# Two graph edge convolutions, then an edge-attention layer, over node tables

A Trainium2 kernel in Tile, and a series of changes to it. Each change is traced through the code, then its result is given.

The kernel first computes node tables and per-edge index data, then runs two edge convolutions and one attention layer over chunks of `TPC` = 8 tiles of 128 edges. Per chunk, indirect DMAs on the GpSimd queue gather node rows, the Tensor engine multiplies one-hot matrices to expand and sum rows, and the Vector and Scalar engines do the elementwise work. The attention layer gathers chunks into runs of up to `G` = 8, transposes their logits into PSUM and finds segment maxima by a forward and a backward scan, with the neighbour flags of `nbs_d` and `nbe_d` closing each segment. Tiles rotate in tagged pools, and dependencies recorded per tile order engines and DMAs. Chunks that do not fit a window of nodes are handled by loops whose trip counts are loaded at run time.

## The inputs

The reference program's inputs, by name, type and shape:

~~~text
x: float32 [6250, 128]
src: int32 [200000]
dst: int32 [200000]
edge_attr_4: float32 [200000, 4]
L0_gnn_t_emb: float32 [512]
L0_gnn_c1_w1: float32 [260, 128]
L0_gnn_c1_b1: float32 [128]
L0_gnn_c1_g: float32 [128]
L0_gnn_c1_bt: float32 [128]
L0_gnn_c1_w2: float32 [128, 128]
L0_gnn_c1_b2: float32 [128]
L0_gnn_c2_w1: float32 [260, 128]
L0_gnn_c2_b1: float32 [128]
L0_gnn_c2_g: float32 [128]
L0_gnn_c2_bt: float32 [128]
L0_gnn_c2_w2: float32 [128, 128]
L0_gnn_c2_b2: float32 [128]
L0_gnn_tm_w: float32 [512, 128]
L0_gnn_tm_b: float32 [128]
L0_gnn_n1_g: float32 [128]
L0_gnn_n1_b: float32 [128]
L0_gnn_n2_g: float32 [128]
L0_gnn_n2_b: float32 [128]
L0_gnn_qw: float32 [128, 128]
L0_gnn_qb: float32 [128]
L0_gnn_kw: float32 [128, 128]
L0_gnn_kb: float32 [128]
L0_gnn_vw: float32 [128, 128]
L0_gnn_vb: float32 [128]
L0_gnn_ew: float32 [4, 8]
L0_gnn_eb: float32 [8]
L0_gnn_ow: float32 [128, 128]
L0_gnn_ob: float32 [128]
L0_gnn_an_g: float32 [128]
L0_gnn_an_b: float32 [128]
~~~

## The kernel

This version passes the check below. Parts that the changes do not touch are left out, as marked.

~~~python
from contextlib import ExitStack
import concourse.bass as bass
import concourse.tile as tile
from concourse import mybir, bass_isa
from concourse.masks import make_identity
from concourse._compat import with_exitstack
FP = mybir.dt.float32
BF = mybir.dt.bfloat16
I32 = mybir.dt.int32
AF = mybir.ActivationFunctionType
ALU = mybir.AluOpType
AX = mybir.AxisListType
DVE = mybir.EngineType.DVE
SP = mybir.EngineType.SP
ORDERED = (DVE, SP, mybir.EngineType.Activation, mybir.EngineType.PE)
STOP = object()
PSUM = bass.MemoryType.PSUM
DRAM = bass.MemoryType.DRAM
P = 128
D = 128
H = 8
HD = 16
NT = 1
CH = NT * P
TPC = 8
EPC = TPC * P
G = 8
GC = 2
BN = 4
LG = 2
WN = 112
SOON = 24
TAILS = [7, 7, 6, 5, 4, 3, 4]
BY_ACT = 60
KE = 5
KW = WN + KE
DB = D + H
PITCH = D + 4
VK = H * (HD + 1)
KV = 2 * D
EPS = 1e-5
BIG = 1e30
PAD_DST = 1 << 20
@with_exitstack
def kernel_body(ctx: ExitStack, tc: tile.TileContext, x, src, dst, eat, w, out):
    nc = tc.nc
    N = x.shape[0]
    EI = src.shape[1]
    NCH = -(-EI // TPC)
    EW = NCH * TPC
    NW = -(-N // P)
    FULL = N // P
    TAIL = N - FULL * P
    const = ctx.enter_context(tc.tile_pool(name="const", bufs=1))
    tab = ctx.enter_context(tc.tile_pool(name="tab", bufs=1))
    dram = ctx.enter_context(tc.tile_pool(name="dram", bufs=1, space=DRAM))
    gpc = ctx.enter_context(ExitStack())
    gp_conv = gpc.enter_context(tc.tile_pool(name="gpc", bufs=4))
    hpc = gpc.enter_context(tc.tile_pool(name="hpc", bufs=1))
    h0 = hpc.tile([P, NW, D], FP, name="h0")
    def by_chunk(t):
        return t.rearrange("p (c t) -> p c t", t=TPC)
    def by_quarter(op, n):
        q = -(-n // 4)
        for a in range(0, n, q):
            op(slice(a, min(a + q, n)))
    ident = const.tile([P, P], FP, name="ident")
    make_identity(nc, ident)
    iota_i = hpc.tile([P, P], I32, name="iota_i")
    nc.gpsimd.iota(iota_i, pattern=[[1, P]], base=0, channel_multiplier=0)
    iota_pi = const.tile([P, 1], I32, name="iota_pi")
    nc.gpsimd.iota(iota_pi, pattern=[[1, 1]], base=0, channel_multiplier=1)
    iota_j = const.tile([P, P], FP, name="iota_j")
    iota_p = const.tile([P, 1], FP, name="iota_p")
    eps_t = const.tile([P, 1], FP, name="eps_t")
# ... lines 76 to 78 left out
    minus_p = const.tile([P, 1], FP, name="minus_p")
    nc.vector.tensor_scalar(minus_p, iota_p, -1.0, None, ALU.mult)
    src_i = const.tile([P, EW], I32, name="src_i")
    wab = {i: hpc.tile([P, 2 * D], FP, name=f"wab_{i}") for i in (1, 2)}
    def load_wab(i):
        for j in range(2):
            nc.sync.dma_start(out=wab[i][:, j * D:(j + 1) * D], in_=w[f"c{i}_w1"][j * D:(j + 1) * D, :])
    def centre(pool, t, n):
        mean = pool.tile([P, 2 * H], FP, name="mean")
# ... lines 88 to 93 left out
    def load_row(queue, name):
        v = w[name]
        rows[name] = const.tile([P, D], FP, name=f"r_{name}")
        queue.dma_start(
            out=rows[name], in_=bass.AP(tensor=v.tensor, offset=v.offset, ap=[[0, P], [1, D]]))
    def attribute_rows(pool, i):
        t = pool.tile([5, D], FP, name="wcb")
        nc.sync.dma_start(out=t[0:4, :], in_=w[f"c{i}_w1"][2 * D:2 * D + 4, :])
        nc.sync.dma_start(out=t[4:5, :], in_=w[f"c{i}_b1"][None, :])
        return t
    flat = tab.tile([P, (NW + 1) * VK], FP, name="flat")
    U = flat[:, :(NW + 1) * PITCH].rearrange("p (w c) -> p w c", c=PITCH)
    T = flat.rearrange("p (w h c) -> p w h c", h=H, c=HD + 1)
    cnt = tab.tile([P, 2, NW], FP, name="cnt")
    M = tab.tile([P, NW + 1, H], FP, name="M")
    kf = tab.tile([P, 1], FP, name="kf")
    h2_d = dram.tile([NW * P, D], FP, name="h2_d")
    a_d = {i: dram.tile([(NW + 1) * P, D], FP, name=f"a_d{i}") for i in (1, 2, 3)}
    b_d = {i: dram.tile([NW * P, D], FP, name=f"b_d{i}") for i in (1, 2)}
    kv_d = dram.tile([NW * P, KV], FP, name="kv_d")
    wc_d = {i: dram.tile([KE, D], FP, name=f"wc_d{i}") for i in (1, 2)}
    web_d = dram.tile([KE, DB], FP, name="web_d")
    dwl_d = dram.tile([P, EW], FP, name="dwl_d")
    dmod_d = dram.tile([P, EW], FP, name="dmod_d")
    rel_d = dram.tile([EW, P], FP, name="rel_d")
    nbs_d = dram.tile([EW, P], BF, name="nbs_d")
    nbe_d = dram.tile([EW, P], BF, name="nbe_d")
    dm0 = const.tile([P, EW], BF, name="dm0")
    ef = const.tile([P, EW], BF, name="ef")
    mask = const.tile([P, 2, NCH], FP, name="mask")
    nm2 = const.tile([P, 2, NCH], FP, name="nm2")
    lo_i = const.tile([P, NCH], I32, name="lo_i")
    w0_i = const.tile([P, NCH], I32, name="w0_i")
    w0_f = const.tile([P, NCH], FP, name="w0_f")
    trips_i = const.tile([1, NCH], I32, name="trips_i")
    nout_i = const.tile([1, 1], I32, name="nout_i")
    NWD = max(0, (NW - 8) // BN * BN)
    fix_i = {i: const.tile([1, 2], I32, name=f"fix_i{i}") for i in (1, 3)}
    def by_node(table_d, wi, m):
        return table_d[wi * P:(wi + m) * P, :].rearrange("(w p) c -> p w c", p=P)
    def to_rows(t, d_, scale, ps, sb, k, queue):
        m = min(4 * P, EW - k)
        full = m // P
        for i in range(-(-m // P)):
            n = min(P, m - i * P)
            nc.tensor.transpose(ps[:n, i, :], t[:, k + i * P:k + i * P + n], ident)
        yield
        if full:
            nc.scalar.activation(sb[:, :full, :], ps[:, :full, :], AF.Copy, scale=scale)
        if n < P:
            nc.scalar.activation(sb[:n, i, :], ps[:n, i, :], AF.Copy, scale=scale)
        yield
        if full:
            queue.dma_start(
                out=d_[k:k + full * P, :].rearrange("(i q) p -> q i p", q=P), in_=sb[:, :full, :])
        if n < P:
            queue.dma_start(out=d_[k + i * P:k + m, :], in_=sb[:n, i, :])
        yield
    with tc.tile_pool(name="node0", bufs=1) as np_, tc.tile_pool(name="prep", bufs=1) as pp, \
            tc.tile_pool(name="rot", bufs=3) as rt, tc.tile_pool(name="rows", bufs=2) as rp, \
            tc.tile_pool(name="ps_t", bufs=3, space=PSUM) as pst, \
            tc.tile_pool(name="ps_o", bufs=4, space=PSUM) as pso:
        A = h0
        if TAIL:
            nc.vector.memset(A[:, FULL, :], 0.0)
        d_i = pp.tile([P, EW], I32, name="d_i")
        prev_i = pp.tile([P, EW], I32, name="prev_i")
        step = 8
        def load_x(a, eng):
            b = min(a + step, FULL)
            if b > a:
                eng.dma_start(out=A[:, a:b, :], in_=x[a * P:b * P, :].rearrange("(w p) c -> p w c", p=P))
# ... lines 166 to 189 left out
        zeros = np_.tile([P, D], FP, name="zeros")
# ... lines 191 to 193 left out
        st0 = np_.tile([P, 3, NW], FP, name="st0")
        keep = {}
        for a in range(0, NW, 4):
# ... lines 197 to 202 left out
            sq = rt.tile([P, 4, D], FP, name="sq0")
# ... lines 204 to 209 left out
            tp = pst.tile([P, 4, P], FP, name="tp")
            for i in range(m):
                nc.tensor.transpose(tp[:, i, :], A[:, a + i, :], ident)
            tT = np_.tile([P, 4, P], FP, name=f"tT{a}")
            nc.scalar.copy(tT[:, :m, :], tp[:, :m, :])
            o = pso.tile([P, 4, P], FP, name="o")
            for i in range(m):
                nc.tensor.matmul(o[:, i, :], lhsT=tT[:, i, :], rhs=wab[1][:, D:], start=True, stop=True)
            b = rt.tile([P, 4, D], FP, name="b0")
# ... lines 219 to 221 left out
        d_f = pp.tile([P, EW], FP, name="d_f")
        nc.vector.tensor_copy(d_f, d_i)
        red = pp.tile([P, 2, NCH], FP, name="red")
        redm = pp.tile([P, 2, NCH], FP, name="redm")
        tmp = pp.tile([P, EW], FP, name="tmp")
        not_first = pp.tile([P, 1], FP, name="not_first")
# ... lines 228 to 235 left out
        for a, (m, tT) in keep.items():
            o = pso.tile([P, 4, P], FP, name="o")
            for i in range(m):
                nc.tensor.matmul(o[:, i, :], lhsT=tT[:, i, :], rhs=wab[1][:, :D], start=True, stop=True)
            b = rt.tile([P, 4, D], FP, name="a0")
            nc.scalar.copy(b[:, :m, :], o[:, :m, :])
            last = nc.sync.dma_start(out=by_node(a_d[1], a, m), in_=b[:, :m, :])
        low = pp.tile([P, NCH], FP, name="low")
        nc.vector.tensor_scalar(low, redm[:, 0, :], -1.0, None, ALU.mult)
        good = pp.tile([P, NCH], FP, name="good")
        nc.vector.tensor_scalar(good, redm[:, 1, :], 0.5, None, ALU.is_lt)
        rel = pp.tile([P, EW], FP, name="rel")
        main = pp.tile([P, EW], FP, name="main")
        def over(t, c):
            return t[:, c, None].to_broadcast([P, c.stop - c.start, TPC])
        def relative(c):
            r, m = by_chunk(rel)[:, c, :], by_chunk(main)[:, c, :]
            nc.vector.tensor_tensor(r, by_chunk(d_f)[:, c, :], over(low, c), ALU.subtract)
            nc.vector.scalar_tensor_tensor(m, r, float(WN), over(good, c), ALU.is_lt, ALU.mult)
            nc.vector.scalar_tensor_tensor(r, r, 1.0, m, ALU.add, ALU.mult)
            nc.vector.tensor_scalar(r, r, 1.0, None, ALU.subtract)
        by_quarter(relative, NCH)
        for k in range(0, EW, 4 * P):
            for _ in to_rows(rel, rel_d, 1.0, pst.tile([P, 4, P], FP, name="tp"),
                             rp.tile([P, 4, P], FP, name="sb"), k, nc.scalar):
                pass
        nc.vector.tensor_copy(lo_i, low)
        nc.vector.tensor_scalar(w0_i, lo_i, 7, None, ALU.arith_shift_right)
        nc.vector.tensor_copy(w0_f, w0_i)
        lm_i = pp.tile([P, NCH], I32, name="lm_i")
        nc.vector.tensor_scalar(lm_i, lo_i, P - 1, None, ALU.bitwise_and)
        lm = pp.tile([P, NCH], FP, name="lm")
# ... lines 268 to 270 left out
        dm_i = pp.tile([P, EW], I32, name="dm_i")
        nc.vector.tensor_scalar(dm_i, d_i, P - 1, None, ALU.bitwise_and)
        nc.vector.tensor_copy(tmp, dm_i)
        by_quarter(lambda a: nc.vector.scalar_tensor_tensor(
            tmp[:, a], tmp[:, a], 1.0, main[:, a], ALU.add, ALU.mult), EW)
        nc.vector.tensor_scalar(dm0, tmp, 1.0, None, ALU.subtract)
    NPK = 3
    pk = [const.tile([P, DB], FP, name=f"pk{j}") for j in range(NPK)]
    for t in pk:
        nc.vector.memset(t, 0.0)
    temb = hpc.tile([P, D], FP, name="temb")
    squares = {n: const.tile([P, D], FP, name=f"w_{n}") for n in ("c1_w2", "c2_w2", "ow")}
    qkv_t = const.tile([P, 3, D], FP, name="qkv_t")
    def spread(i):
        sizes, n = (TAILS[::-1], G) if i == 3 else ([GC] + [1] * 4, GC)
        rest, out = NCH, []
        while rest:
            out.insert(0, min(rest, sizes.pop(0) if sizes else n))
            rest -= out[0]
        return out
# ... lines 291 to 317 left out
    at_i = {i: const.tile([1, max(len(plans[i]), 1)], I32, name=f"at_i{i}") for i in (1, 3)}
    for i in (1, 3):
        plans[i] = plan_batches(i)
    def deferred(dp, ps):
        def tiles(*names):
            return [dp.tile([P, EW], t, name=n) for n, t in names]
        i1, i2, f1, f2 = tiles(("i1", I32), ("i2", I32), ("f1", FP), ("f2", BF))
        def batches():
            later = dp.tile([1, NCH + 1], FP, name="later")
            zero = dp.tile([1, NCH], FP, name="zero")
# ... lines 328 to 333 left out
            for i in (1, 3):
# ... lines 335 to 338 left out
                row = dp.tile([1, NCH], FP, name="brow")
# ... lines 340 to 343 left out
                row2 = dp.tile([1, NCH], FP, name="brow2")
# ... lines 345 to 349 left out
        def to_mend():
            for i in (1, 3):
                t = dp.tile([1, 2], FP, name="mend")
                q = dp.tile([1, 1], I32, name="mend_i")
# ... lines 354 to 362 left out
        last = {i: dp.tile([1, 1], FP, name=f"last{i}") for i in (1, 3)}
        most = dp.tile([1, 1], FP, name="most")
        red = dp.tile([P, NCH], FP, name="redd")
        is_end = dp.tile([P, 2], FP, name="is_end")
        row = dp.tile([1, 4, NCH], FP, name="row")
        hi_i = dp.tile([1, NCH], I32, name="hi_i")
        def bank():
            return ps.tile([P, 4, P], FP, name="nd", tag="nd")
        def as_row(t, to):
            for k in range(0, NCH, P):
                n = min(P, NCH - k)
                tp = bank()
                nc.tensor.transpose(tp[:n, 0, :], t[:, k:k + n], ident)
                yield
                col = dp.tile([P, 1], FP, name="col")
                nc.vector.tensor_reduce(col[:n], tp[:n, 0, :], AX.X, ALU.max)
                yield
                tp = bank()
                nc.tensor.transpose(tp[:1, 0, :n], col[:n], ident[:n, :n])
                yield
                nc.vector.tensor_copy(to[:, k:k + n], tp[:1, 0, :n])
                yield
        def in_rows(t, d_):
            for k in range(0, EW, 4 * P):
                yield from to_rows(t, d_, -BIG, bank(), dp.tile([P, 4, P], BF, name="sbd"), k, nc.sync)
        def weights():
# ... lines 389 to 398 left out
            web = dp.tile([5, DB], FP, name="web")
# ... lines 400 to 416 left out
        def time():
            TD = w["t_emb"].shape[0]
            KT = TD // P
            te = dp.tile([P, KT], FP, name="te")
            nc.sync.dma_start(out=te, in_=w["t_emb"].rearrange("(k p) -> p k", p=P))
            tmw = dp.tile([P, KT, D], FP, name="tmw")
# ... lines 423 to 426 left out
            teb = dp.tile([P, KT, P], FP, name="teb")
# ... lines 428 to 440 left out
        yield
        nc.vector.memset(i2[0:1, 0:1], 0)
        if EI < EW:
            for t in (i1, i2):
                nc.vector.memset(t[:, EI:], PAD_DST)
        nc.sync.dma_start(out=i1[:, :EI], in_=dst)
        nc.sync.dma_start(out=i2[1:113, :EI], in_=dst[0:112, :])
        nc.sync.dma_start(out=i2[113:P, :EI], in_=dst[112:P - 1, :])
        nc.sync.dma_start(out=i2[0:1, 1:EI], in_=dst[P - 1:P, :EI - 1])
        nc.vector.tensor_scalar(is_end[:, 0:1], iota_p, 0.0, None, ALU.is_equal)
        nc.vector.tensor_scalar(is_end[:, 1:2], iota_p, float(P - 1), None, ALU.is_equal)
        yield
        by_quarter(lambda a: nc.vector.tensor_tensor(f1[:, a], i2[:, a], i1[:, a], ALU.not_equal), EW)
        nc.vector.tensor_scalar(by_chunk(f1)[:, :, 0], by_chunk(f1)[:, :, 0], is_end[:, 0:1], None, ALU.max)
        nc.vector.memset(i2[:, EI - 1:], PAD_DST)
        nc.sync.dma_start(out=i2[0:112, :EI], in_=dst[1:113, :])
        nc.sync.dma_start(out=i2[112:P - 1, :EI], in_=dst[113:P, :])
        nc.sync.dma_start(out=i2[P - 1:P, :EI - 1], in_=dst[0:1, 1:])
        yield
        yield from in_rows(f1, nbs_d)
        by_quarter(lambda a: nc.vector.tensor_tensor(f1[:, a], i2[:, a], i1[:, a], ALU.not_equal), EW)
        nc.vector.tensor_scalar(
            by_chunk(f1)[:, :, TPC - 1], by_chunk(f1)[:, :, TPC - 1], is_end[:, 1:2], None, ALU.max)
        yield
        nc.vector.tensor_copy(ef, f1)
        yield
        yield from in_rows(f1, nbe_d)
        nc.vector.tensor_copy(f1, i1)
        nc.vector.tensor_scalar(f2, dm0, 0.0, None, ALU.is_ge)
        yield
        by_quarter(lambda a: nc.vector.scalar_tensor_tensor(
            f2[:, a], f1[:, a], float(N), f2[:, a], ALU.is_lt, ALU.subtract), EW)
        yield
        nc.vector.tensor_reduce(red, by_chunk(f2), AX.X, ALU.max)
        yield
        yield from as_row(red, row[:, 0, :])
        by_quarter(lambda a: nc.vector.scalar_tensor_tensor(
            f1[:, a], f1[:, a], float(N), f1[:, a], ALU.is_lt, ALU.mult), EW)
        yield
        nc.vector.tensor_reduce(red, by_chunk(f1), AX.X, ALU.max)
        yield
        yield from as_row(red, row[:, 1, :])
        nc.vector.tensor_copy(hi_i, row[:, 1, :])
        nc.vector.tensor_scalar(hi_i, hi_i, 7, None, ALU.arith_shift_right)
        nc.vector.tensor_copy(row[:, 2, :], hi_i)
        nc.vector.tensor_tensor(row[:, 2, :], row[:, 2, :], w0_f[0:1, :], ALU.subtract)
        nc.vector.scalar_tensor_tensor(row[:, 2, :], row[:, 2, :], 1.0, row[:, 0, :], ALU.add, ALU.mult)
        nc.vector.tensor_copy(trips_i, row[:, 2, :])
        nc.vector.tensor_reduce(most, row[:, 2, :], AX.X, ALU.max)
        nc.vector.tensor_scalar(most, most, 0.5, float(NCH), ALU.is_gt, ALU.mult)
        nc.vector.tensor_scalar(nout_i, most, float(NCH - EI // TPC), 0.0, ALU.subtract, ALU.max)
        yield
        to_mend()
        yield
        nc.vector.tensor_scalar(i2, i1, 7, None, ALU.arith_shift_right)
        yield
        nc.vector.tensor_copy(f1, i2)
        yield
        by_quarter(lambda a: nc.vector.scalar_tensor_tensor(
            f1[:, a], f1[:, a], 1.0, f2[:, a], ALU.add, ALU.mult), EW)
        yield
        nc.vector.tensor_scalar(f1, f1, 1.0, None, ALU.subtract)
        yield
        nc.sync.dma_start(out=dwl_d, in_=f1)
        yield
        nc.vector.tensor_scalar(i1, i1, P - 1, None, ALU.bitwise_and)
        yield
        nc.vector.tensor_copy(f1, i1)
        yield
        nc.sync.dma_start(out=dmod_d, in_=f1)
    WHY = "a window of the table, by the prep above"
    def value(t, c, engine, top):
        return nc.values_load(t[0:1, c:c + 1] if isinstance(c, int) else t[0:1, bass.ds(c, 1)],
                              engines=[engine], min_val=0, max_val=top,
                              skip_runtime_bounds_check_because=WHY)
    class Chunk:
        oh = None
    def load_group(c, pools):
        n = min(LG, NCH - c)
        m = min(n * TPC, EI - c * TPC)
        t = pools["ohT"].tile([P, LG, EPC], FP, name="ohT")
# ... lines 522 to 527 left out
    def loads(c, pools, rows_d, ahead):
# ... lines 529 to 538 left out
        g = c + (LG if ahead == 1 else 1)
        if g % LG == 0 and g < NCH:
            load_group(g, pools)
        k.ohT = pools[c // LG][:, c % LG, :k.nt * P]
        return k
    def compared(k):
        nc.scalar.activation(k.ohT[:WN, :], k.ohT[:WN, :], AF.Square, bias=minus_p[:WN])
        nc.scalar.activation(k.ohT[:WN, :], k.ohT[:WN, :], AF.Relu, bias=1.0, scale=-4.0)
    def gather(k, g, table_d):
        for t in range(k.nt):
            nc.gpsimd.indirect_dma_start(
                out=g[:, t, :table_d.shape[1]], out_offset=None, in_=table_d,
                in_offset=bass.IndirectOffsetOnAxis(ap=k.src[:, t:t + 1], axis=0))
    def onehot(k, pools, iota):
        k.oh = pools["oh"].tile([P, TPC, P], FP, name="oh")
        return nc.vector.tensor_tensor(
            k.oh[:, :k.nt, :], iota[:, None, :].to_broadcast([P, k.nt, P]),
            k.dm[:, :, None].to_broadcast([P, k.nt, P]), ALU.is_equal)
    def mend(i, body, pools, batch):
        why = "a count of loops, by the prep above"
        some = nc.values_load(fix_i[i][0:1, 0:1], min_val=0, max_val=1, skip_runtime_bounds_check_because=why)
        with tc.For_i(0, some, 1):
            leftovers(body, pools)
            if NWD:
                n = nc.values_load(fix_i[i][0:1, 1:2], min_val=0, max_val=NWD // BN,
                                   skip_runtime_bounds_check_because=why)
                with tc.For_i(0, n, 1) as r:
                    batch(nc.s_assert_within(NWD - BN - r * BN, 0, NWD - BN, skip_runtime_bounds_check_because=WHY))
    def leftovers(body, pools):
# ... lines 568 to 571 left out
        def at(c, m):
            return slice(c * m, (c + 1) * m) if isinstance(c, int) else bass.ds(c * m, m)
        def one(c):
# ... lines 575 to 577 left out
            with tc.For_i(0, n, 1) as r:
                k = Chunk()
                k.nt = TPC
                k.ea = lp.tile([KE, EPC], FP, name="l_ea")
# ... lines 582 to 585 left out
                else:
                    k.src = lp.tile([P, TPC], I32, name="l_src")
                    nc.sync.dma_start(out=k.src, in_=src[:, at(c, TPC)])
                    nc.sync.dma_start(out=k.ea, in_=eat[:, at(c, EPC)])
                dw = lp.tile([P, TPC], FP, name="l_dw")
                nc.sync.dma_start(out=dw, in_=dwl_d[:, at(c, TPC)])
                k.dm = lp.tile([P, TPC], FP, name="l_dm")
# ... lines 593 to 605 left out
    def left_rows(k, pools, rows_d, bank):
        lp = pools["left"]
        k.rows = lp.tile([P, DB], FP, name="l_rows")
# ... lines 609 to 611 left out
        k.ohf = lp.tile([P, TPC, P], FP, name="l_ohf")
# ... lines 613 to 618 left out
    def in_order(start):
        last = {}
        for i in nc.cur_bb.bb.instructions[start:]:
            if i.engine in last:
                tc.add_manual_dep(
# ... lines 624 to 676 left out
    class Nodes:
        def __init__(self, pool, bank):
            self.pool, self.bank = pool, bank
        def tile(self, m, tag, **kw):
            return self.pool.tile([P, BN, D], FP, name=f"n_{tag}", tag=tag, **kw)[:, :m, :]
        def turned(self, t, m, tag="x"):
            tp = self.bank()
            for j in range(m):
                nc.tensor.transpose(tp[:, j, :], t[:, j, :], ident)
            out = self.tile(m, tag)
            nc.scalar.copy(out, tp[:, :m, :])
            return out
        def times(self, tT, m, rhs):
            o = self.bank()
            for j in range(m):
                nc.tensor.matmul(o[:, j, :], lhsT=tT[:, j, :], rhs=rhs, start=True, stop=True)
            return o[:, :m, :]
        def squares_of(self, A, m):
            sq = self.tile(m, "x")
            nc.scalar.activation(sq, A, AF.Square)
            return sq.rearrange("p w (g c) -> p (w g) c", c=HD)
        def scaled(self, A, m, g, b):
            n = m * H
            v = A.rearrange("p w (g c) -> p (w g) c", c=HD)
            nc.vector.tensor_tensor(v, v, self.rs[:, :n, None].to_broadcast([P, n, HD]), ALU.mult)
            for r, op in ((g, ALU.mult), (b, ALU.add)):
                nc.vector.tensor_tensor(A, A, rows[r][:, None, :].to_broadcast([P, m, D]), op)
    def rows_of(table_d, w, m):
        at = bass.ds(w * P, m * P) if not isinstance(w, int) else slice(w * P, (w + m) * P)
        return table_d[at, :].rearrange("(w p) c -> p w c", p=P)
    def span(w, m):
        return bass.ds(w, m) if not isinstance(w, int) else slice(w, w + m)
    def conv_nodes(b, i, w, m, idle=0):
        at = span(w, m)
        c = b.pool.tile([P, 2, BN], FP, name="n_c")
# ... lines 712 to 718 left out
        st = b.tile(m, "x")
# ... lines 720 to 725 left out
        A = b.tile(m, "A")
# ... lines 727 to 754 left out
        for rhs, bias, d_ in ends:
# ... lines 756 to 758 left out
            if done:
                nc.sync.dma_start(out=rows_of(done[0], w, m), in_=done[1])
            t = b.tile(m, "o")
            if bias:
                nc.vector.tensor_tensor(t, o, rows[bias][:, None, :].to_broadcast([P, m, D]), ALU.add)
            else:
                nc.scalar.copy(t, o)
                yield
            done = d_, t
        if bias:
            yield
        nc.sync.dma_start(out=rows_of(done[0], w, m), in_=done[1])
    def attention_nodes(b, w, m):
        at = span(w, m)
        rec = b.pool.tile([P, BN, H], FP, name="n_rec")[:, :m, :]
        nc.vector.tensor_scalar(rec, T[:, at, :, HD], 1e-6, None, ALU.max)
        nc.vector.reciprocal(rec, rec)
        st = b.tile(m, "x")
        nc.vector.tensor_tensor(
            st.rearrange("p w (h c) -> p w h c", c=HD), T[:, at, :, :HD],
            rec[:, :, :, None].to_broadcast([P, m, H, HD]), ALU.mult)
        hx = [b.pool.tile([P, BN, D], FP, name=f"n_{n}") for n in ("h2", "xr")]
        nc.sync.dma_start(out=hx[0][:, :m, :], in_=rows_of(h2_d, w, m))
        whole = m if not isinstance(w, int) else min(m, FULL - w)
        if whole > 0:
            nc.sync.dma_start(out=hx[1][:, :whole, :], in_=rows_of(x, w, whole))
        if whole < m:
            nc.sync.dma_start(out=hx[1][:TAIL, whole, :], in_=x[FULL * P:N, :])
        yield
        tT = b.turned(st, m)
        yield "held"
        o = b.times(tT, m, squares["ow"])
        yield
        A = b.tile(m, "A")
        nc.vector.tensor_tensor(A, o, rows["ob"][:, None, :].to_broadcast([P, m, D]), ALU.add)
        sq = b.squares_of(A, m)
        yield
        nc.vector.tensor_reduce(b.var(), sq, AX.X, ALU.add)
        yield "root"
        b.scaled(A, m, "an_g", "an_b")
        yield
        nc.vector.tensor_tensor(A, A, hx[0][:, :m, :], ALU.add)
        if whole > 0:
            nc.vector.tensor_tensor(A[:, :whole, :], A[:, :whole, :], hx[1][:, :whole, :], ALU.add)
        if whole < m:
            nc.vector.tensor_tensor(A[:TAIL, whole, :], A[:TAIL, whole, :], hx[1][:TAIL, whole, :], ALU.add)
        yield
        if whole > 0:
            nc.sync.dma_start(out=rows_of(out, w, whole), in_=A[:, :whole, :])
        if whole < m:
            nc.sync.dma_start(out=out[FULL * P:N, :], in_=A[:TAIL, whole, :])
    def nodes_of(b, i, w, m):
        return attention_nodes(b, w, m) if i == 3 else conv_nodes(b, i, w, m)
    def own_root(b, var, n):
        sd = b.pool.tile([P, BN * H], FP, name="n_sd")
        nc.scalar.activation(sd[:, :n], var[:, :n], AF.Sqrt, bias=eps_t, scale=1.0 / HD)
        yield
        b.rs = b.pool.tile([P, BN * H], FP, name="n_rs")
        nc.vector.reciprocal(b.rs[:, :n], sd[:, :n])
    def with_root(b, batch):
        var = b.pool.tile([P, BN * H], FP, name="n_var")
# ... lines 820 to 824 left out
    def batch_at_once(b, i, w):
        for _ in with_root(b, nodes_of(b, i, w, BN)):
            pass
    def last_nodes(i):
        with tc.tile_pool(name="lastn", bufs=1) as lp, tc.tile_pool(name="lastp", bufs=6, space=PSUM) as ps:
            n = NW - NWD
            var, sd, rs = (lp.tile([P, n * H], FP, name=f"ln_{t}") for t in ("var", "sd", "rs"))
            going = []
            for a in range(0, n, 3):
                m = min(3, n - a)
                b = Nodes(lp_of(lp, a), lambda: ps.tile([P, BN, D], FP, name="ln_ps"))
# ... lines 836 to 844 left out
    class lp_of:
        def __init__(self, pool, a):
            self.pool, self.a = pool, a
        def tile(self, shape, dtype, name, tag=None):
            rot = {} if tag not in ("x", "o") else {"bufs": 2}
            return self.pool.tile(shape, dtype, name=f"{name}_{self.a}", tag=f"{tag or name}_{self.a}", **rot)
    def conv(i):
# ... lines 852 to 855 left out
        with ExitStack() as es:
            pool = lambda n, b, **kw: es.enter_context(tc.tile_pool(name=f"{n}{i}", bufs=b, **kw))
# ... lines 858 to 861 left out
            hs = [hp.tile([P, TPC, PITCH], FP, name=f"h{j}") for j in range(GC + 2)]
# ... lines 863 to 865 left out
            cps = ps_.tile([P, 4 * D], FP, name="cps")
# ... lines 867 to 871 left out
            nodes = Nodes(np_of(np_, "A", "o"), lambda: nd.tile([P, BN, D], FP, name="nd", tag="nd"))
            side = es.enter_context(ExitStack())
            aside = iter(())
            if i == 1:
                aside = deferred(side.enter_context(tc.tile_pool(name="dp", bufs=1)), nd)
            def over_edges(r, n):
                return r[:, None, :].to_broadcast([P, n, D])
            def hidden(k, terms):
                k.m = ps_.tile([P, TPC, D], FP, name="m", tag="m", bufs=2)
# ... lines 881 to 884 left out
            def first(k, var, j):
                n = k.nt
                k.mt = k.h[:, :n, :D]
                nc.vector.tensor_tensor(k.mt, k.m[:, :n], k.g[:, :n], ALU.add)
                sq = wk.tile([P, TPC, D], FP, name="sq")
                nc.scalar.activation(sq[:, :n], k.mt, AF.Square)
                at = j * TPC * H
                return lambda: nc.vector.tensor_reduce(
                    var[:, at:at + n * H], sq[:, :n].rearrange("p t (g c) -> p (t g) c", c=HD), AX.X, ALU.add)
            NV = GC * TPC * H
            def deviations(n, var, also=0):
                sd = vp.tile([P, NV + BN * H], FP, name="sd")
                nc.scalar.activation(sd[:, :n + also], var[:, :n + also], AF.Sqrt, bias=eps_t, scale=1.0 / HD)
                return sd
# ... lines 899 to 905 left out
            def summed(k):
                k.u = ps_.tile([P, 3, PITCH], FP, name="u", tag="u", bufs=2)
                for t in range(k.nt):
                    nc.tensor.matmul(k.u[:, 0, :wide], lhsT=k.oh[:, t, :], rhs=k.h[:, t, :wide],
                                     start=(t == 0), stop=(t == k.nt - 1))
            def by_window(k):
                for q in range(2):
                    nc.scalar.activation(k.u[:, 1 + q, :wide], k.u[:, 0, :wide], AF.Copy,
                                         scale=mask[:, q, k.c:k.c + 1])
            def add_late(k):
                s = U[:, bass.ds(value(w0_i, k.c, DVE, NW - 1), 2), :wide]
                nc.vector.tensor_tensor(s, s, k.u[:, 1:, :wide], ALU.add)
            class Stage:
# ... lines 919 to 921 left out
                def fetch(self, c):
                    k = loads(c, pools, a_d[i], self.ahead)
                    k.g = gp.tile([P, TPC, D], FP, name="g")
# ... lines 925 to 927 left out
                def finish(self):
                    pass
                def products(self, k):
                    hidden(k, [(k.ohT[:KW], k.pk[:KW, :D])])
                def first(self, k):
                    if self.j == 0:
                        self.var = vp.tile([P, NV + BN * H], FP, name="var")
                    k.reduce = first(k, self.var, self.j)
                    self.j += 1
                def reduce(self, k):
                    k.reduce()
                def early(self, ks, n, then):
                    for k in [ks[c] for c in sorted(ks) if c <= n and ks[c].oh is None][:1]:
                        if n == NCH - 1 or k.c <= self.next:
                            onehot(k, pools, iota)
                def root(self, run):
                    if run:
                        n = sum(k.nt for k in run) * H
                        self.sd = deviations(n, self.var, NV + BN * H - n if self.roots else 0)
                        self.j = 0
                def second(self, run, ks, first):
                    if run and ks and run[0].c <= ks[-1].c:
                        self.inverse(run)
# ... lines 951 to 965 left out
                def inverse(self, run):
                    if run:
                        n = sum(k.nt for k in run) * H
                        nc.vector.reciprocal(rs_ps[:, :n], self.sd[:, :n])
                        for j, k in enumerate(run):
                            k.rs = rs_ps[:, j * TPC * H:(j * TPC + k.nt) * H]
                        if self.roots:
                            nodes.rs = np_.tile([P, BN * H], FP, name="n_rs")
                            nc.vector.reciprocal(nodes.rs, self.sd[:, NV:])
                        self.roots = False
# ... lines 976 to 991 left out
            wcl = pools["left"].tile([KE, D], FP, name="wcl")
            nc.sync.dma_start(out=wcl, in_=wc_d[i])
            def left(k):
                left_rows(k, pools, a_d[i], nodes.bank)
                k.g = gp.tile([P, TPC, D], FP, name="g")
# ... lines 997 to 999 left out
                var = vp.tile([P, NV + BN * H], FP, name="var")
# ... lines 1001 to 1009 left out
    class np_of:
        def __init__(self, pool, *two):
            self.pool, self.two = pool, two
        def tile(self, shape, dtype, name, tag=None):
            rot = {} if tag not in self.two else {"bufs": 2}
            return self.pool.tile(shape, dtype, name=name, tag=tag or name, **rot)
# ... lines 1016 to 1022 left out
    with ExitStack() as es:
        pool = lambda n, b, **kw: es.enter_context(tc.tile_pool(name=f"{n}a", bufs=b, **kw))
# ... lines 1025 to 1027 left out
        us = [ps_.tile([P, 512], FP, name=f"us{j}") for j in range(2)]
        AL, UP, IO = VK + H + 1, VK + 3 * H + 1, 3 * VK + 3 * H + 1
        iota_b = wk.tile([P, D], BF, name="iota_b")
# ... lines 1031 to 1033 left out
        def iota_of(k):
            return us[k.c % 2][:, IO:IO + D // 2].bitcast(BF)
        def banks():
            return ps_.tile([P, 2, 512], FP, name="blk", tag="blk")
        def bank():
            return banks()[:, 0, :].rearrange("p (t e) -> p t e", e=P)
        nodes = Nodes(np_of(pool("np", 1)), bank)
        TB = 3
        WHOLE = TPC // TB
        def products(k, terms):
            k.qe = ps_.tile([P, WHOLE + 1, 512], FP, name="qe", tag="qe")
# ... lines 1045 to 1049 left out
        def banks_of(nt):
            full, rest = divmod(nt, TB)
            return [(slice(0, full), TB)] * (full > 0) + [(slice(full, full + 1), rest)] * (rest > 0)
        def logits(k, lg):
            ebs = wk.tile([P, TPC, H], FP, name="ebs")
            parts = []
            for b, n in banks_of(k.nt):
                qe = k.qe[:, b, :n * DB].rearrange("p b (t c) -> p b t c", c=DB)
                t = slice(b.start * TB, b.start * TB + n * (b.stop - b.start))
                parts.append((qe, t, n))
                kk = k.g[:, t, :D].rearrange("p (b t) c -> p b t c", t=n)
                nc.vector.tensor_tensor(kk, qe[:, :, :, :D], kk, ALU.mult)
            for qe, t, n in parts:
                nc.scalar.copy(ebs[:, t, :].rearrange("p (b t) c -> p b t c", t=n), qe[:, :, :, D:])
            l3 = wk.tile([P, TPC, H], FP, name="l3")
            nc.vector.tensor_reduce(
                l3[:, :k.nt], k.g[:, :k.nt, :D].rearrange("p t (h c) -> p t h c", c=HD), AX.X, ALU.add)
            nc.vector.tensor_tensor(lg[:, :k.nt], l3[:, :k.nt], ebs[:, :k.nt], ALU.add)
        def load_runs(run, bp):
            nb = {}
            for name, d_ in (("nbs", nbs_d), ("nbe", nbe_d)):
                nb[name] = bp.tile([G * H, EPC], BF, name=name)
                for j, c in enumerate(run):
                    nc.sync.dma_start(
                        out=nb[name][j * H:(j + 1) * H, :],
                        in_=d_[c * TPC:(c + 1) * TPC, :].rearrange("t p -> (t p)")[None, :].to_broadcast([H, EPC]))
            return nb
        def maxima(run, lg, nb, bp):
            n, c0 = len(run), run[0].c
            nt = max(k.nt for k in run)
            q, m = n * H, nt * P
            fw = bp.tile([G * H, EPC], FP, name="fw")
            lt = banks().rearrange("p a c -> p (a c)")[:q, :m]
            for a in range(2):
                for t in range(4 * a, min(4 * a + 4, nt)):
                    nc.tensor.transpose(
                        lt[:, t * P:(t + 1) * P], lg[:, t, :n, :].rearrange("p c h -> p (c h)"), ident)
                yield
            nc.vector.tensor_tensor_scan(lt, nb["nbs"][:q, :m], lt, -BIG, ALU.add, ALU.max)
            nc.vector.tensor_tensor_scan(
                fw[:q, m - 1::-1], nb["nbe"][:q, m - 1::-1], lt[:, ::-1], -BIG, ALU.add, ALU.max)
            rm = banks()[:, 0, :].rearrange("p (t g h) -> p t g h", t=TPC, g=G)
            for t in range(nt):
                nc.tensor.transpose(rm[:, t, :n, :].rearrange("p c h -> p (c h)"), fw[:q, t * P:(t + 1) * P], ident[:q, :q])
            yield
            wl = vp.tile([P, TPC, G, H], FP, name="wl")
            e3 = ef[:, c0 * TPC:(c0 + n) * TPC].rearrange("p (c t) -> p t c", t=TPC)
            nc.vector.tensor_tensor(lg[:, :nt, :n, :], lg[:, :nt, :n, :], rm[:, :nt, :n, :], ALU.subtract)
            pe = ps_.tile([P, TPC, G, H], FP, name="pe", tag="pe")
            nc.scalar.activation(pe[:, :nt, :n, :], lg[:, :nt, :n, :], AF.Exp)
            for t in range(nt):
                nc.vector.tensor_tensor(
                    wl[:, t, :n, :], rm[:, t, :n, :], e3[:, t, :, None].to_broadcast([P, n, H]), ALU.mult)
            for j, k in enumerate(run):
                k.pe, k.wl = pe[:, :k.nt, j, :], wl[:, :k.nt, j, :]
        def weighted(k):
            k.v = vp.tile([P, TPC, VK + H + 1], FP, name="v", bufs=2)
# ... lines 1107 to 1111 left out
        def sums(k, wide):
            k.u = us[k.c % 2]
            for t in range(k.nt):
                nc.tensor.matmul(k.u[:, :wide], lhsT=k.oh[:, t, :], rhs=k.v[:, t, :wide],
                                 start=(t == 0), stop=(t == k.nt - 1))
        def merge(k, m, tt, cm, n):
            mn = wk.tile([P, n, H], FP, name="mn")
            nc.vector.tensor_tensor(mn, cm, m, ALU.max)
            d = wk.tile([P, 2, n, H], FP, name="d")
# ... lines 1121 to 1125 left out
            k.be = wk.tile([P, n, H], FP, name="be")
# ... lines 1127 to 1137 left out
        def merge_late(k):
            pres = k.u[:, VK + H:VK + H + 1]
            nm = wk.tile([P, 2], FP, name="nm")
            nc.vector.scalar_tensor_tensor(
                nm, pres.to_broadcast([P, 2]), BIG, nm2[:, :, k.c], ALU.mult, ALU.add)
            cm = wk.tile([P, 2, H], FP, name="cm")
# ... lines 1144 to 1146 left out
        def add_late(k):
            add(k, t3[:, bass.ds(k.win, 2), :], 2)
        def onehot_by_act(k):
            k.oh = pools["oh"].tile([P, TPC, P], FP, name="oh")
            for t in range(k.nt):
                nc.scalar.activation(k.oh[:, t, :], iota_j, AF.Square, bias=k.dm[:, t:t + 1], scale=-1.0)
            nc.scalar.activation(k.oh[:, :k.nt, :], k.oh[:, :k.nt, :], AF.Relu, bias=1.0, scale=-1.0)
        class Stage:
# ... lines 1155 to 1157 left out
            def __init__(self, bp):
                self.bp = bp
                self.runs = list(steps_of(3)[0].values())
                self.nb = load_runs(self.runs.pop(0), bp)
            def fetch(self, c):
                k = loads(c, pools, a_d[3], self.ahead)
                k.g = gp.tile([P, TPC, KV], FP, name="g")
                gather(k, k.g, kv_d)
                return k
            def products(self, k):
                products(k, [(k.ohT[:KW], k.pk[:KW])])
            def first(self, k):
                if self.j == 0:
                    self.lg = wk.tile([P, TPC, G, H], FP, name="lg")
                if k.nt < TPC:
                    nc.vector.memset(self.lg[:, k.nt:, self.j, :], 0.0)
                logits(k, self.lg[:, :, self.j, :])
                self.j += 1
            def reduce(self, k):
                pass
            def early(self, ks, n, then):
                if then and then[0] >= NCH - BY_ACT:
                    onehot_by_act(ks[then[0]])
            def root(self, run):
                if self.nb is None and self.runs:
                    self.nb = load_runs(self.runs.pop(0), self.bp)
            def second(self, run, ks, first):
                pieces = iter(())
                if run:
                    pieces = maxima(run, self.lg, self.nb, self.bp)
                    self.nb, self.j = None, 0
                own = bool(run and ks and ks[0] is run[0])
                if own:
                    next(pieces, None)
                    for k in ks[1:2]:
# ... lines 1193 to 1199 left out
                    for _ in pieces:
                        pass
                for n, k in enumerate(ks):
                    mine = pieces if n == len(ks) - 1 else iter(())
                    next(mine, None)
                    if k.oh is None:
# ... lines 1206 to 1222 left out
            def finish(self):
                for _ in self.pieces:
                    pass
            def batch(self, j):
                w = nc.values_load(at_i[3][0:1, j:j + 1], engines=[DVE, SP], min_val=0,
                                   max_val=max(NWD - BN, 0), skip_runtime_bounds_check_because=WHY)
                return with_root(nodes, attention_nodes(nodes, w, BN))
# ... lines 1230 to 1235 left out
        with tc.tile_pool(name="bpa", bufs=1) as bp, tc.tile_pool(name="ohTa", bufs=2) as pools["ohT"]:
            pipeline(3, Stage(bp))
        pools["left"] = pool("left", 1)
        webl = pools["left"].tile([KE, DB], FP, name="webl")
        nc.sync.dma_start(out=webl, in_=web_d)
        def left(k):
# ... lines 1242 to 1244 left out
            k.g = gp.tile([P, TPC, KV], FP, name="g")
            gather(k, k.g, kv_d)
            products(k, [(k.ohf.rearrange("p t e -> p (t e)"), k.rows), (k.ea, webl)])
            lg = lp.tile([P, TPC, H], FP, name="l_lg")
            logits(k, lg)
            neg = lp.tile([P, 4, P], FP, name="l_neg")
            part = lp.tile([P, H, 2], FP, name="l_part")
            junk = lp.tile([P, 4, P], FP, name="l_junk")
# ... lines 1253 to 1260 left out
            cm = lp.tile([P, H], FP, name="l_cm")
            nc.vector.tensor_reduce(cm, part, AX.X, ALU.max)
            me = ps_.tile([P, TPC, H], FP, name="l_me", tag="pe")
# ... lines 1264 to 1267 left out
            k.pe = lp.tile([P, TPC, H], FP, name="l_pe")
# ... lines 1269 to 1276 left out
_WEIGHTS = ['t_emb', 'c1_w1', 'c1_b1', 'c1_g', 'c1_bt', 'c1_w2', 'c1_b2', 'c2_w1', 'c2_b1', 'c2_g',
            'c2_bt', 'c2_w2', 'c2_b2', 'tm_w', 'tm_b', 'n1_g', 'n1_b', 'n2_g', 'n2_b', 'qw', 'qb',
            'kw', 'kb', 'vw', 'vb', 'ew', 'eb', 'ow', 'ob', 'an_g', 'an_b']
def kernel(**inputs):
# ... lines 1281 to 1286 left out
    def columns(a, fill):
        flat = np.full((chunks * CH,), fill, a.dtype)
        flat[:n_edges] = a
        return np.ascontiguousarray(flat.reshape(chunks, NT, P).transpose(2, 0, 1).reshape(P, chunks * NT))
# ... lines 1291 to 1295 left out
    def given(name, a):
        arrays[f"in_{name}_dram"] = a
        return nc.dram_tensor(f"in_{name}_dram", a.shape, mybir.dt.from_np(a.dtype), kind="ExternalInput").ap()
    args = [given("x", x), given("src", columns(src, 0)), given("dst", columns(dst, PAD_DST)), given("eat", eat)]
    w = {n: given(n, np.ascontiguousarray(inputs[f"L0_gnn_{n}"])) for n in _WEIGHTS}
    out = nc.dram_tensor("out_0_dram", x.shape, FP, kind="ExternalOutput").ap()
# ... lines 1302 to 1306 left out
~~~

## The check

Each version is built for the chip and then run in the instruction-level simulator with its race detector on. The run must end, and the outputs must be finite and agree with the reference within bounds. A version can fail by a data race (a PSUM bank conflict among them), a semaphore race, a deadlock, NaN or inf, wrong values, a read of memory that it has not written, or a refusal by the build. The simulator fills memory that was never written with NaN and refuses most reads of bytes that still belong to an earlier tile. Tile gives a tile its slot at its first write; tiles of one tag take their slots in the order in which the code first writes them, while other ready work may be reordered; a deadlock over slots is found when the kernel is built.

## Change 1, to the kernel above

~~~diff
--- before.py
+++ after.py
@@ -1070,9 +1070,10 @@
             for name, d_ in (("nbs", nbs_d), ("nbe", nbe_d)):
                 nb[name] = bp.tile([G * H, EPC], BF, name=name)
                 for j, c in enumerate(run):
+                    n = min(TPC, EI - c * TPC)
                     nc.sync.dma_start(
-                        out=nb[name][j * H:(j + 1) * H, :],
-                        in_=d_[c * TPC:(c + 1) * TPC, :].rearrange("t p -> (t p)")[None, :].to_broadcast([H, EPC]))
+                        out=nb[name][j * H:(j + 1) * H, :n * P],
+                        in_=d_[c * TPC:c * TPC + n, :].rearrange("t p -> (t p)")[None, :].to_broadcast([H, n * P]))
             return nb
         def maxima(run, lg, nb, bp):
             n, c0 = len(run), run[0].c
@@ -1169,8 +1170,6 @@
             def first(self, k):
                 if self.j == 0:
                     self.lg = wk.tile([P, TPC, G, H], FP, name="lg")
-                if k.nt < TPC:
-                    nc.vector.memset(self.lg[:, k.nt:, self.j, :], 0.0)
                 logits(k, self.lg[:, :, self.j, :])
                 self.j += 1
             def reduce(self, k):
~~~

The change has `load_runs` fill only the `n * P` columns of `nbs` and `nbe` that a chunk's real tiles cover, and drops the `memset` of `self.lg` past `k.nt`. Two things are to be checked: whether every element of `lg` that `maxima` transposes up to `nt` has been written, and whether every column of `nb["nbs"]` and `nb["nbe"]` that the scans read has been loaded.

`first` hands `logits` the slice `self.lg[:, :, self.j, :]`, and `logits` writes `lg[:, :k.nt]`. `spread(3)` makes the last group 4 chunks; a short chunk `NCH - 1` sits there as j = 3 with `n = EI - (NCH - 1) * 8` tiles, fewer than 8. `nt = max(k.nt for k in run)` is 8 from its full neighbours, so the transposes for t from n to 7 move words of `lg` that this run never wrote. That is one fault.

`nbs` comes from pool `bpa` with `bufs=1`, so every run reuses the same bytes. Rows 24 to 31 are now loaded up to column `n * P`. The first scan reads `nb["nbs"][:q, :m]` with q = 32 and m = 1024, so it takes columns `n * P` to 1023 of those rows, bytes of an earlier run's `nbs`. The transposes on `lg` come before this scan in the code, but the read that the simulator refuses is this one of `nbs`. A chip would not be harmed: the stale values are finite, and the `nbe` flag of the last real edge cuts them off.

Verdict: it reads memory that it has not written, or goes out of bounds.

Result: the version read memory that it had not written, or went out of bounds.

~~~text
RuntimeError: Attempt to read data for sbuf tensor nbs_49589 (id: 4676) accessed memory that's potentially conflicting with
  - nbs_48784 (line 1071, id: 4577)
~~~

## Change 2, to the kernel above

~~~diff
--- before.py
+++ after.py
@@ -60,10 +60,6 @@
     h0 = hpc.tile([P, NW, D], FP, name="h0")
     def by_chunk(t):
         return t.rearrange("p (c t) -> p c t", t=TPC)
-    def by_quarter(op, n):
-        q = -(-n // 4)
-        for a in range(0, n, q):
-            op(slice(a, min(a + q, n)))
     ident = const.tile([P, P], FP, name="ident")
     make_identity(nc, ident)
     iota_i = hpc.tile([P, P], I32, name="iota_i")
@@ -245,16 +241,14 @@
         good = pp.tile([P, NCH], FP, name="good")
         nc.vector.tensor_scalar(good, redm[:, 1, :], 0.5, None, ALU.is_lt)
         rel = pp.tile([P, EW], FP, name="rel")
+        nc.vector.tensor_tensor(
+            by_chunk(rel), by_chunk(d_f), low[:, :, None].to_broadcast([P, NCH, TPC]), ALU.subtract)
         main = pp.tile([P, EW], FP, name="main")
-        def over(t, c):
-            return t[:, c, None].to_broadcast([P, c.stop - c.start, TPC])
-        def relative(c):
-            r, m = by_chunk(rel)[:, c, :], by_chunk(main)[:, c, :]
-            nc.vector.tensor_tensor(r, by_chunk(d_f)[:, c, :], over(low, c), ALU.subtract)
-            nc.vector.scalar_tensor_tensor(m, r, float(WN), over(good, c), ALU.is_lt, ALU.mult)
-            nc.vector.scalar_tensor_tensor(r, r, 1.0, m, ALU.add, ALU.mult)
-            nc.vector.tensor_scalar(r, r, 1.0, None, ALU.subtract)
-        by_quarter(relative, NCH)
+        nc.vector.scalar_tensor_tensor(
+            by_chunk(main), by_chunk(rel), float(WN), good[:, :, None].to_broadcast([P, NCH, TPC]),
+            ALU.is_lt, ALU.mult)
+        nc.vector.scalar_tensor_tensor(rel, rel, 1.0, main, ALU.add, ALU.mult)
+        nc.vector.tensor_scalar(rel, rel, 1.0, None, ALU.subtract)
         for k in range(0, EW, 4 * P):
             for _ in to_rows(rel, rel_d, 1.0, pst.tile([P, 4, P], FP, name="tp"),
                              rp.tile([P, 4, P], FP, name="sb"), k, nc.scalar):
@@ -271,8 +265,7 @@
         dm_i = pp.tile([P, EW], I32, name="dm_i")
         nc.vector.tensor_scalar(dm_i, d_i, P - 1, None, ALU.bitwise_and)
         nc.vector.tensor_copy(tmp, dm_i)
-        by_quarter(lambda a: nc.vector.scalar_tensor_tensor(
-            tmp[:, a], tmp[:, a], 1.0, main[:, a], ALU.add, ALU.mult), EW)
+        nc.vector.scalar_tensor_tensor(tmp, tmp, 1.0, main, ALU.add, ALU.mult)
         nc.vector.tensor_scalar(dm0, tmp, 1.0, None, ALU.subtract)
     NPK = 3
     pk = [const.tile([P, DB], FP, name=f"pk{j}") for j in range(NPK)]
@@ -450,7 +443,7 @@
         nc.vector.tensor_scalar(is_end[:, 0:1], iota_p, 0.0, None, ALU.is_equal)
         nc.vector.tensor_scalar(is_end[:, 1:2], iota_p, float(P - 1), None, ALU.is_equal)
         yield
-        by_quarter(lambda a: nc.vector.tensor_tensor(f1[:, a], i2[:, a], i1[:, a], ALU.not_equal), EW)
+        nc.vector.tensor_tensor(f1, i2, i1, ALU.not_equal)
         nc.vector.tensor_scalar(by_chunk(f1)[:, :, 0], by_chunk(f1)[:, :, 0], is_end[:, 0:1], None, ALU.max)
         nc.vector.memset(i2[:, EI - 1:], PAD_DST)
         nc.sync.dma_start(out=i2[0:112, :EI], in_=dst[1:113, :])
@@ -458,7 +451,7 @@
         nc.sync.dma_start(out=i2[P - 1:P, :EI - 1], in_=dst[0:1, 1:])
         yield
         yield from in_rows(f1, nbs_d)
-        by_quarter(lambda a: nc.vector.tensor_tensor(f1[:, a], i2[:, a], i1[:, a], ALU.not_equal), EW)
+        nc.vector.tensor_tensor(f1, i2, i1, ALU.not_equal)
         nc.vector.tensor_scalar(
             by_chunk(f1)[:, :, TPC - 1], by_chunk(f1)[:, :, TPC - 1], is_end[:, 1:2], None, ALU.max)
         yield
@@ -468,14 +461,12 @@
         nc.vector.tensor_copy(f1, i1)
         nc.vector.tensor_scalar(f2, dm0, 0.0, None, ALU.is_ge)
         yield
-        by_quarter(lambda a: nc.vector.scalar_tensor_tensor(
-            f2[:, a], f1[:, a], float(N), f2[:, a], ALU.is_lt, ALU.subtract), EW)
+        nc.vector.scalar_tensor_tensor(f2, f1, float(N), f2, ALU.is_lt, ALU.subtract)
         yield
         nc.vector.tensor_reduce(red, by_chunk(f2), AX.X, ALU.max)
         yield
         yield from as_row(red, row[:, 0, :])
-        by_quarter(lambda a: nc.vector.scalar_tensor_tensor(
-            f1[:, a], f1[:, a], float(N), f1[:, a], ALU.is_lt, ALU.mult), EW)
+        nc.vector.scalar_tensor_tensor(f1, f1, float(N), f1, ALU.is_lt, ALU.mult)
         yield
         nc.vector.tensor_reduce(red, by_chunk(f1), AX.X, ALU.max)
         yield
@@ -496,8 +487,7 @@
         yield
         nc.vector.tensor_copy(f1, i2)
         yield
-        by_quarter(lambda a: nc.vector.scalar_tensor_tensor(
-            f1[:, a], f1[:, a], 1.0, f2[:, a], ALU.add, ALU.mult), EW)
+        nc.vector.scalar_tensor_tensor(f1, f1, 1.0, f2, ALU.add, ALU.mult)
         yield
         nc.vector.tensor_scalar(f1, f1, 1.0, None, ALU.subtract)
         yield
@@ -1070,9 +1060,10 @@
             for name, d_ in (("nbs", nbs_d), ("nbe", nbe_d)):
                 nb[name] = bp.tile([G * H, EPC], BF, name=name)
                 for j, c in enumerate(run):
+                    n = min(TPC, EI - c * TPC)
                     nc.sync.dma_start(
-                        out=nb[name][j * H:(j + 1) * H, :],
-                        in_=d_[c * TPC:(c + 1) * TPC, :].rearrange("t p -> (t p)")[None, :].to_broadcast([H, EPC]))
+                        out=nb[name][j * H:(j + 1) * H, :n * P],
+                        in_=d_[c * TPC:c * TPC + n, :].rearrange("t p -> (t p)")[None, :].to_broadcast([H, n * P]))
             return nb
         def maxima(run, lg, nb, bp):
             n, c0 = len(run), run[0].c
@@ -1169,8 +1160,6 @@
             def first(self, k):
                 if self.j == 0:
                     self.lg = wk.tile([P, TPC, G, H], FP, name="lg")
-                if k.nt < TPC:
-                    nc.vector.memset(self.lg[:, k.nt:, self.j, :], 0.0)
                 logits(k, self.lg[:, :, self.j, :])
                 self.j += 1
             def reduce(self, k):
~~~

The change replaces each `by_quarter` call by full-width instructions, trims the `load_runs` loads to a chunk's real tiles, and drops the `memset` of `self.lg`. Two things are to be checked: whether the full-width in-place forms on `rel`, `tmp`, `f1` and `f2` compute the same elements, and whether all of `lg`, `nbs` and `nbe` that `maxima` reads is written in a run with a short chunk.

`by_quarter` cut n columns into slices of `-(-n // 4)` that meet end to end, so each column was computed once. The full-width forms apply the same operations at the same offsets: `low[:, :, None]` and `good[:, :, None]` repeat one value over a chunk's 8 columns, as `over` did, and each in-place form on `rel`, `tmp`, `f1` or `f2` writes an element where it was read. No column feeds another, so this place holds.

`spread(3)` ends with a group of 4 chunks. A short chunk there, j = 3, loads rows 24 to 31 of `nbs` up to `n * P` with n below 8, while `nt` is 8 from the full chunks. The first scan reads `nb["nbs"][:q, :m]`, 32 rows by 1024 columns. Pool `bpa` has `bufs=1`, so columns from `n * P` on are bytes of an earlier run's `nbs`, and the simulator refuses the read. The missing `memset` leaves a like hole in `lg`, a second fault; the transposes on `lg` come before this scan in the code, but the refused read is that of `nbs`. A chip would survive: the stale values are finite and the `nbe` flag of the last real edge cuts them off.

Verdict: it reads memory that it has not written, or goes out of bounds.

Result: the version read memory that it had not written, or went out of bounds.

~~~text
RuntimeError: Attempt to read data for sbuf tensor nbs_49559 (id: 4676) accessed memory that's potentially conflicting with
  - nbs_48754 (line 1061, id: 4577)
~~~

## Change 3, to the kernel above

This one passes the check and is taken as given; later changes start from it.

~~~diff
--- before.py
+++ after.py
@@ -271,8 +271,7 @@
         dm_i = pp.tile([P, EW], I32, name="dm_i")
         nc.vector.tensor_scalar(dm_i, d_i, P - 1, None, ALU.bitwise_and)
         nc.vector.tensor_copy(tmp, dm_i)
-        by_quarter(lambda a: nc.vector.scalar_tensor_tensor(
-            tmp[:, a], tmp[:, a], 1.0, main[:, a], ALU.add, ALU.mult), EW)
+        nc.vector.scalar_tensor_tensor(tmp, tmp, 1.0, main, ALU.add, ALU.mult)
         nc.vector.tensor_scalar(dm0, tmp, 1.0, None, ALU.subtract)
     NPK = 3
     pk = [const.tile([P, DB], FP, name=f"pk{j}") for j in range(NPK)]
~~~

## Change 4, on top of change 3

~~~diff
--- before.py
+++ after.py
@@ -60,10 +60,6 @@
     h0 = hpc.tile([P, NW, D], FP, name="h0")
     def by_chunk(t):
         return t.rearrange("p (c t) -> p c t", t=TPC)
-    def by_quarter(op, n):
-        q = -(-n // 4)
-        for a in range(0, n, q):
-            op(slice(a, min(a + q, n)))
     ident = const.tile([P, P], FP, name="ident")
     make_identity(nc, ident)
     iota_i = hpc.tile([P, P], I32, name="iota_i")
@@ -245,16 +241,14 @@
         good = pp.tile([P, NCH], FP, name="good")
         nc.vector.tensor_scalar(good, redm[:, 1, :], 0.5, None, ALU.is_lt)
         rel = pp.tile([P, EW], FP, name="rel")
+        nc.vector.tensor_tensor(
+            by_chunk(rel), by_chunk(d_f), low[:, :, None].to_broadcast([P, NCH, TPC]), ALU.subtract)
         main = pp.tile([P, EW], FP, name="main")
-        def over(t, c):
-            return t[:, c, None].to_broadcast([P, c.stop - c.start, TPC])
-        def relative(c):
-            r, m = by_chunk(rel)[:, c, :], by_chunk(main)[:, c, :]
-            nc.vector.tensor_tensor(r, by_chunk(d_f)[:, c, :], over(low, c), ALU.subtract)
-            nc.vector.scalar_tensor_tensor(m, r, float(WN), over(good, c), ALU.is_lt, ALU.mult)
-            nc.vector.scalar_tensor_tensor(r, r, 1.0, m, ALU.add, ALU.mult)
-            nc.vector.tensor_scalar(r, r, 1.0, None, ALU.subtract)
-        by_quarter(relative, NCH)
+        nc.vector.scalar_tensor_tensor(
+            by_chunk(main), by_chunk(rel), float(WN), good[:, :, None].to_broadcast([P, NCH, TPC]),
+            ALU.is_lt, ALU.mult)
+        nc.vector.scalar_tensor_tensor(rel, rel, 1.0, main, ALU.add, ALU.mult)
+        nc.vector.tensor_scalar(rel, rel, 1.0, None, ALU.subtract)
         for k in range(0, EW, 4 * P):
             for _ in to_rows(rel, rel_d, 1.0, pst.tile([P, 4, P], FP, name="tp"),
                              rp.tile([P, 4, P], FP, name="sb"), k, nc.scalar):
@@ -449,7 +443,7 @@
         nc.vector.tensor_scalar(is_end[:, 0:1], iota_p, 0.0, None, ALU.is_equal)
         nc.vector.tensor_scalar(is_end[:, 1:2], iota_p, float(P - 1), None, ALU.is_equal)
         yield
-        by_quarter(lambda a: nc.vector.tensor_tensor(f1[:, a], i2[:, a], i1[:, a], ALU.not_equal), EW)
+        nc.vector.tensor_tensor(f1, i2, i1, ALU.not_equal)
         nc.vector.tensor_scalar(by_chunk(f1)[:, :, 0], by_chunk(f1)[:, :, 0], is_end[:, 0:1], None, ALU.max)
         nc.vector.memset(i2[:, EI - 1:], PAD_DST)
         nc.sync.dma_start(out=i2[0:112, :EI], in_=dst[1:113, :])
@@ -457,7 +451,7 @@
         nc.sync.dma_start(out=i2[P - 1:P, :EI - 1], in_=dst[0:1, 1:])
         yield
         yield from in_rows(f1, nbs_d)
-        by_quarter(lambda a: nc.vector.tensor_tensor(f1[:, a], i2[:, a], i1[:, a], ALU.not_equal), EW)
+        nc.vector.tensor_tensor(f1, i2, i1, ALU.not_equal)
         nc.vector.tensor_scalar(
             by_chunk(f1)[:, :, TPC - 1], by_chunk(f1)[:, :, TPC - 1], is_end[:, 1:2], None, ALU.max)
         yield
@@ -467,14 +461,12 @@
         nc.vector.tensor_copy(f1, i1)
         nc.vector.tensor_scalar(f2, dm0, 0.0, None, ALU.is_ge)
         yield
-        by_quarter(lambda a: nc.vector.scalar_tensor_tensor(
-            f2[:, a], f1[:, a], float(N), f2[:, a], ALU.is_lt, ALU.subtract), EW)
+        nc.vector.scalar_tensor_tensor(f2, f1, float(N), f2, ALU.is_lt, ALU.subtract)
         yield
         nc.vector.tensor_reduce(red, by_chunk(f2), AX.X, ALU.max)
         yield
         yield from as_row(red, row[:, 0, :])
-        by_quarter(lambda a: nc.vector.scalar_tensor_tensor(
-            f1[:, a], f1[:, a], float(N), f1[:, a], ALU.is_lt, ALU.mult), EW)
+        nc.vector.scalar_tensor_tensor(f1, f1, float(N), f1, ALU.is_lt, ALU.mult)
         yield
         nc.vector.tensor_reduce(red, by_chunk(f1), AX.X, ALU.max)
         yield
@@ -495,8 +487,7 @@
         yield
         nc.vector.tensor_copy(f1, i2)
         yield
-        by_quarter(lambda a: nc.vector.scalar_tensor_tensor(
-            f1[:, a], f1[:, a], 1.0, f2[:, a], ALU.add, ALU.mult), EW)
+        nc.vector.scalar_tensor_tensor(f1, f1, 1.0, f2, ALU.add, ALU.mult)
         yield
         nc.vector.tensor_scalar(f1, f1, 1.0, None, ALU.subtract)
         yield
@@ -548,9 +539,9 @@
             nc.gpsimd.indirect_dma_start(
                 out=g[:, t, :table_d.shape[1]], out_offset=None, in_=table_d,
                 in_offset=bass.IndirectOffsetOnAxis(ap=k.src[:, t:t + 1], axis=0))
-    def onehot(k, pools, iota):
+    def onehot(k, pools, iota, engine=nc.vector):
         k.oh = pools["oh"].tile([P, TPC, P], FP, name="oh")
-        return nc.vector.tensor_tensor(
+        return engine.tensor_tensor(
             k.oh[:, :k.nt, :], iota[:, None, :].to_broadcast([P, k.nt, P]),
             k.dm[:, :, None].to_broadcast([P, k.nt, P]), ALU.is_equal)
     def mend(i, body, pools, batch):
~~~

The change removes `by_quarter`, writes its remaining uses as full-width instructions, and gives `onehot` an `engine` parameter that defaults to `nc.vector`. Two things are to be checked: whether the full-width forms, with `low` and `good` broadcast over all `NCH` chunks, compute the same elements of `rel`, `main`, `f1` and `f2`, and whether every caller of `onehot` still issues the same instruction on the same engine.

In the version it starts from, `over(low, c)` repeated `low[c]` over a chunk's 8 columns; `low[:, :, None].to_broadcast([P, NCH, TPC])` does the same for all `NCH` chunks at once, and `good` likewise. The order per column stays: subtract into `rel`, compare into `main`, `(rel + 1) * main`, then minus 1.0. No column reads another, so running each step over all columns first gives the same `rel` and `main`. In `deferred`, `f1` from `i2` and `i1`, `f2` from `f1` and `f2`, and `f1` from itself, once together with `f2`, use equal offsets for input and output, so an element is read before its own write. The refill of `i2` by `memset` and DMA now waits for one reader of `i2` where it waited for each slice's.

`onehot` took three parameters, so a call valid before passes those three. The new parameter comes last, and its default `nc.vector` is evaluated at the `def`, after `nc = tc.nc`. Such a call, like `onehot(k, pools, iota)` in `early`, therefore issues the same `tensor_tensor` with `ALU.is_equal` on the Vector engine, into the same tile of `pools["oh"]`.

Verdict: it passes the check.

Result: the version passed the check.
